# A change to a kernel

A Trainium2 kernel in raw Bass. Each change is traced through the code before it is run; then its result is given, and at the end why.

## The inputs

From the reference program:

~~~python
kernel_name = 'mk_adj_preln_d2_adj_r2_0d8f07'
~~~

The reference program's inputs, by name, type and shape:

~~~text
x: float32 [64, 128, 512]
adj: int32 [64, 128, 128]
L0_gnn_weight: float32 [512, 512]
L0_gnn_wq: float32 [512, 512]
L0_gnn_wk: float32 [512, 512]
L1_gnn_Wq: float32 [512, 512]
L1_gnn_bq: float32 [512]
L1_gnn_Wk: float32 [512, 512]
L1_gnn_bk: float32 [512]
L1_gnn_Wv: float32 [512, 512]
L1_gnn_bv: float32 [512]
L1_gnn_Wo: float32 [512, 512]
L1_gnn_bo: float32 [512]
~~~

## The kernel

This version passes the check below. Parts that the changes do not touch are left out, as marked.

~~~python
from contextlib import ExitStack
import concourse.bass as bass
from concourse import mybir
F32 = mybir.dt.float32
F32R = mybir.dt.float32r
I32 = mybir.dt.int32
ALU = mybir.AluOpType
ACT = mybir.ActivationFunctionType
AXIS = mybir.AxisListType
P = 128
D = 512
C = D // P
HEADS = 16
DH = D // HEADS
HC = P // DH
PAIR = 2
UNITS = C * PAIR
SLOTS = 4
SCALE = float(DH) ** -0.5
EPS = 1e-5
BIG = 1e38
def graph_layers_kernel(nc, x, xT, adj, adjT, w0, wq0T, wk0T, wq1, bq1, wk1, bk1, wv1, bv1, wo1, bo1, out):
    graphs = x.shape[0]
    pairs = graphs // PAIR
# ... lines 25 to 27 left out
    out_pairs = out.rearrange("(g b) n d -> g n b d", b=PAIR)
    norm_rows = nc.dram_tensor("norm_rows", [2, PAIR, P], F32)
    ctx = ExitStack()
    with ctx:
        def sb(name, shape, dtype=F32):
            return ctx.enter_context(nc.sbuf_tensor(name, shape, dtype))
        def sem(name):
            return ctx.enter_context(nc.semaphore(name))
        def parts(name):
            return sb(name + "_hi", [P, C, D], F32R), sb(name + "_lo", [P, C, D], F32R)
# ... lines 38 to 41 left out
        v_hi, v_lo = parts("wv")
        o_hi, o_lo = parts("wo")
        bq = sb("bq", [P, C])
        bk = sb("bk", [P, C])
        bv = sb("bv", [P, C])
# ... lines 47 to 49 left out
        xs = sb("xs", [P, 2, PAIR, D])
# ... lines 51 to 69 left out
        hT1_hi = sb("hT1_hi", [P, C, PAIR, P], F32R)
        hT1_lo = sb("hT1_lo", [P, C, PAIR, P], F32R)
# ... lines 72 to 84 left out
        attT_hi = sb("attT_hi", [P, C, PAIR, P], F32R)
        attT_lo = sb("attT_lo", [P, C, PAIR, P], F32R)
        banks = ctx.enter_context(nc.psum_tensor("banks", [P, 8, D], F32))
        tr_bank = [7, 7, 4, 7, 0, 3, 6, 7]
        qk_bank = [1, 3, 6, 7]
        pv_bank = [4, 5]
        x0_bank, x1_bank, t_bank = [1, 2], [1, 2], [7, 6]
        hw_bank, v_bank, o_bank = [5, 6], [4, 5], [5, 6]
        alpha_bank = 6
        m_bank = [0, 3, 4, 5]
        last_o_bank = [1, 2]
        last_pv_bank = [5, 6]
        w0_in = [sem(f"w0_in{c}") for c in range(C)]
        wraw_in = [sem(f"wraw_in{i}") for i in range(5)]
        bias_in = sem("bias_in")
        zeros_ready = sem("zeros_ready")
        ident_zero = sem("ident_zero")
        ident_ready = sem("ident_ready")
# ... lines 103 to 109 left out
        stored = sem("stored")
# ... lines 111 to 142 left out
        bo_added = sem("bo_added")
# ... lines 144 to 146 left out
        v_done = sem("v_done")
        v_ready = sem("v_ready")
        qk_done = sem("qk_done")
        qk_ready = sem("qk_ready")
# ... lines 151 to 157 left out
        probsT_ready = sem("probsT_ready")
        pv_done = sem("pv_done")
        att_hi_ready = sem("att_hi_ready")
        att_split = sem("att_split")
        o_done = sem("o_done")
        y_ready = sem("y_ready")
        xn0 = xT_sb[:].rearrange("p c b n -> p (c b n)").rearrange("p (b d) -> p b d", b=PAIR)
        def wait(eng, semaphore, g, per_pair, more):
            value = g * per_pair + more
            if not isinstance(value, int) or value > 0:
                eng.wait_ge(semaphore, value)
        wq0T_sb = probs[:, 0:SLOTS].rearrange("p s h k -> p s (h k)")
        wk0T_sb = probs[:, SLOTS:UNITS].rearrange("p s h k -> p s (h k)")
        stage = [wq0T_sb, wk0T_sb, xs[:].rearrange("p a b d -> p (a b) d")]
        split_into = [(w_hi, w_lo), (q_hi, q_lo), (k_hi, k_lo), (v_hi, v_lo), (o_hi, o_lo)]
        W0, WQ, WK, WV, WO = range(5)
        staged = [[stage[2]], [xn1[:], v[:]], [stage[0]], [stage[1]], [stage[0]]]
        def over_pairs(eng, step):
            step(0, 0, False, True, True)
            with eng.Fori(1, pairs - 4, 2) as g:
                step(g, 1, True, True, True)
                step(g + 1, 0, True, True, True)
            step(pairs - 3, 1, True, True, True)
            step(pairs - 2, 0, True, True, False)
            step(pairs - 1, 1, True, False, False)
        def over_pairs_alike(eng, step):
            step(0, False, True, True)
            with eng.Fori(1, pairs - 2, 1) as g:
                step(g, True, True, True)
            step(pairs - 2, True, True, False)
            step(pairs - 1, True, False, False)
        block = ctx.enter_context(nc.Block())
        @block.sync
        def _(sp):
            def load_weight(i, w):
                rows = w.rearrange("(c p) o -> p c o", p=P)
                if len(staged[i]) == 1:
                    sp.dma_start(staged[i][0], rows).then_inc(wraw_in[i], 16)
                else:
                    sp.dma_start(staged[i][0], rows[:, 0:2]).then_inc(wraw_in[i], 16)
                    sp.dma_start(staged[i][1], rows[:, 2:4]).then_inc(wraw_in[i], 16)
# ... lines 199 to 207 left out
            def load_adj(n):
                wait(sp, mask_ready, n, 1, 0)
                sp.wait_ge(x_in, 16)
                sp.dma_start(adj_sb[:], adj_pairs[n]).then_inc(adj_in, 16)
                sp.dma_start(adjT_sb[:], adjT_pairs[n]).then_inc(adj_in, 16)
            def load_x(n, parity):
                wait(sp, x1_ready, n, 2, -2)
                sp.wait_ge(x_in, 16)
                sp.dma_start(x_in_sb[:, parity], x_pairs[n]).then_inc(x_in, 16)
            def load_xT(n):
                wait(sp, hT0_ready, n, 1, 0)
                sp.wait_ge(x_in, 16)
                sp.dma_start(xT_sb[:], xT[n]).then_inc(xT_in, 16)
            def write_norm(n):
                wait(sp, ln_rstd[0], n, 1, 1)
                sp.wait_ge(x_in, 16)
                sp.dma_start(norm_rows[0].rearrange("b n -> n b"), mean_var[:, 0, :, 0],
                             allow_slow_non_contiguous=True).then_inc(row_out, 16)
                sp.dma_start(norm_rows[1].rearrange("b n -> n b"), rstd[:, 0],
                             allow_slow_non_contiguous=True).then_inc(row_out, 16)
            def read_norm(n):
                wait(sp, row_out, n, 32, -32)
                sp.wait_ge(x_in, 16)
                sp.dma_start(norm_row[:].rearrange("p w b n -> p (w b n)"),
                             norm_rows.rearrange("(a w) b n -> a (w b n)", a=1).to_broadcast([P, 2 * PAIR * P])
                             ).then_inc(row_in, 16)
            def store(g, parity):
                wait(sp, y_ready, g, 2, 2)
                sp.wait_ge(x_in, 16)
                sp.dma_start(out_pairs[g], xs[:, parity]).then_inc(stored, 16)
            sp.wait_ge(x_in, 16)
            sp.dma_start(x_in_sb[:, 1], x_pairs[1]).then_inc(x_in, 16)
# ... lines 240 to 245 left out
            def step(g, parity, prev, more, more2):
                if more2:
                    load_x(g + 2, parity)
                    load_xT(g + 2)
                    load_adj(g + 2)
                    write_norm(g + 2)
                if prev:
                    store(g - 1, 1 - parity)
                if more2:
                    read_norm(g + 2)
            over_pairs(sp, step)
            for b in range(PAIR):
                sp.wait_ge(y_ready, 2 * (pairs - 1) + b + 1)
                sp.dma_start(out_pairs[pairs - 1][:, b], xs[:, (pairs - 1) % 2, b]).then_inc(stored, 16)
            sp.wait_ge(stored, 16 * (pairs + 1))
        @block.gpsimd
        def _(pool):
            pool.memset(ident[:], 0.0).then_inc(ident_zero, 1)
            pool.wait_ge(ident_zero, 1)
            pool.affine_select(out=ident[:], in_=ident[:], compare_op=ALU.not_equal, fill=1.0, base=0,
                               pattern=[[-1, P]], channel_multiplier=1).then_inc(ident_ready, 1)
            pool.memset(minus_half[:], -0.5).then_inc(exponent_ready, 1)
            pool.wait_ge(exponent_ready, 1)
            def inverse_root(n, which):
                wait(pool, ln_var[which], n, 1, 1)
                pool.tensor_tensor(rstd[:, which], var_eps[:, which], minus_half[:],
                                   ALU.pow).then_inc(ln_rstd[which], 1)
            def add_bo(n, parity, prev, ahead):
                wait(pool, xn1_ready, n, 2, 2)
                if ahead:
                    wait(pool, hT0_split, n, 1, 2)
                elif prev:
                    wait(pool, probs_ready, n, UNITS, 0)
                pool.tensor_tensor(xs[:, parity], xs[:, parity],
                                   bo[:].rearrange("p (a d) -> p a d", a=1).to_broadcast([P, PAIR, D]),
                                   ALU.add).then_inc(bo_added, 1)
            def centre(n):
                wait(pool, xT_in, n, 16, -16)
                wait(pool, row_in, n, 16, -16)
                pool.tensor_tensor(xT_sb[:].rearrange("p c b n -> p c (b n)"),
                                   xT_sb[:].rearrange("p c b n -> p c (b n)"),
                                   norm_row[:, 0:1].rearrange("p w b n -> p w (b n)").to_broadcast([P, C, PAIR * P]),
                                   ALU.subtract).then_inc(xT_centred, 1)
            inverse_root(0, 0)
            inverse_root(1, 0)
            inverse_root(0, 1)
            pool.wait_ge(bias_in, 16 * 4)
            add_bo(0, 0, False, False)
            def step(g, parity, prev, more, more2):
                if more2:
                    inverse_root(g + 2, 0)
                    centre(g + 2)
                if more:
                    inverse_root(g + 1, 1)
                if more:
                    add_bo(g + 1, 1 - parity, prev, more2)
            over_pairs(pool, step)
        @block.scalar
        def _(act):
# ... lines 305 to 308 left out
            act.dma_start(bv[:], bv1.rearrange("(c p) -> p c", p=P),
                          allow_slow_non_contiguous=True).then_inc(bias_in, 16)
            act.dma_start(bo[:], bo1.rearrange("(a d) -> a d", a=1).to_broadcast([P, D])).then_inc(bias_in, 16)
            def split_hi_weight(i):
                act.wait_ge(wraw_in[i], 16 * len(staged[i]))
                for k, raw in enumerate(staged[i]):
                    part = C // len(staged[i])
                    last = nc.scalar.activation(split_into[i][0][:, k * part:(k + 1) * part], raw, ACT.Copy)
                last.then_inc(split_hi, 1)
            def m_row(r):
                act.wait_ge(m_done, r + 1)
                nc.scalar.activation(m_hi[:, r], banks[:, m_bank[r]], ACT.Copy).then_inc(m_hi_ready, 1)
            def relu_h0(n):
                for k in range(2):
                    wait(act, t0_done, n, 2, k + 1)
                    last = nc.scalar.activation(hT0[:, 2 * k:2 * k + 2].rearrange("p c b n -> p (c b n)"),
                                                banks[:, x0_bank[k]], ACT.Relu)
                last.then_inc(hT0_ready, 1)
            def hi_h0(n):
                wait(act, hT0_ready, n, 1, 1)
                wait(act, hw_done, n, 2, 0)
                nc.scalar.activation(hT0_hi[:], hT0[:], ACT.Copy).then_inc(hT0_hi_ready, 1)
            def copy_t(n, k):
                wait(act, t_done, n, 2, k + 1)
                nc.scalar.activation(tT[:, 2 * k:2 * k + 2].rearrange("p c b n -> p (c b n)"),
                                     banks[:, t_bank[k]], ACT.Copy).then_inc(tT_ready, 1)
            def exp_alpha(n):
                wait(act, alpha_max, n, 1, 1)
                for b in range(PAIR):
                    last = nc.scalar.activation(alphaT[:, b], alphaT[:, b], ACT.Exp,
                                                bias=alpha_nmax[:, b:b + 1],
                                                accum_out=alpha_sum[:, b:b + 1])
                last.then_inc(alpha_exp, 1)
            def scale_hw(n, b):
                wait(act, alpha_ready, n, 1, 1)
                wait(act, hw_done, n, 2, b + 1)
                nc.scalar.activation(hw[:, b], banks[:, hw_bank[b]], ACT.Copy,
                                     scale=alpha_rsum[:, b:b + 1]).then_inc(hw_ready, 1)
            def relu_h1(n):
                for k in range(2):
                    wait(act, t1_done, n, 2, k + 1)
                    nc.scalar.activation(hT1_hi[:, 2 * k:2 * k + 2].rearrange("p c b n -> p (c b n)"),
                                         banks[:, x1_bank[k]], ACT.Relu).then_inc(hT1_hi_ready, 1)
            def copy_v(g, b, nth):
                wait(act, v_done, g, 2, nth + 1)
                nc.scalar.activation(v[:, b], banks[:, v_bank[b]], ACT.Copy).then_inc(v_ready, 1)
            def place_qk(g, c):
                wait(act, qk_done, g, 4, c + 1)
                nc.scalar.activation(qT[:, c].rearrange("p b n -> p (b n)"), banks[:, qk_bank[c], 0:PAIR * P],
                                     ACT.Identity, bias=bq[:, c:c + 1])
                nc.scalar.activation(kT[:, c].rearrange("p b n -> p (b n)"), banks[:, qk_bank[c], PAIR * P:],
                                     ACT.Identity, bias=bk[:, c:c + 1]).then_inc(qk_ready, 1)
            def exp_scores(g, u):
                wait(act, max_ready, g, UNITS, u + 1)
                for j in range(HC):
                    last = nc.scalar.activation(probs[:, u, j], probs[:, u, j], ACT.Exp,
                                                bias=nmax[:, u, j:j + 1], accum_out=sums[:, u, j:j + 1])
                last.then_inc(exp_ready, 1)
            def copy_probsT(g, u):
                wait(act, tr_done, g, UNITS, u + 1)
                nc.scalar.activation(probs[:, u].rearrange("p h q -> p (h q)"), banks[:, tr_bank[u]],
                                     ACT.Copy).then_inc(probsT_ready, 1)
            def att_hi(g, half):
                wait(act, pv_done, g, 2, half + 1)
                for c in (2 * half, 2 * half + 1):
                    cols = slice(c % 2 * PAIR * P, (c % 2 + 1) * PAIR * P)
                    last = nc.scalar.activation(attT_hi[:, c].rearrange("p b n -> p (b n)"),
                                                banks[:, pv_bank[half], cols], ACT.Identity, bias=bv[:, c:c + 1])
                last.then_inc(att_hi_ready, 1)
            relu_h0(0)
            for r in range(C):
# ... lines 380 to 393 left out
            copy_t(1, 1)
            act.wait_ge(bias_in, 16 * 4)
            place_qk(0, 0)
            place_qk(0, 1)
            place_qk(0, 2)
            def step(g, prev, more, more2):
                n = g + 1
                if prev and more:
                    copy_t(n, 0)
                if prev:
                    att_hi(g - 1, 0)
                    att_hi(g - 1, 1)
                exp_scores(g, 0)
                if prev and more:
                    copy_t(n, 1)
                exp_scores(g, 1)
                place_qk(g, 3)
                exp_scores(g, 2)
                copy_probsT(g, 0)
                exp_scores(g, 3)
                if more:
                    exp_alpha(n)
                if not prev:
                    scale_hw(n, 0)
                    scale_hw(n, 1)
                copy_probsT(g, 1)
                if not prev:
                    copy_probsT(g, 2)
                exp_scores(g, 4)
                if prev and more:
                    scale_hw(n, 0)
                if prev and more:
                    scale_hw(n, 1)
                if prev:
                    copy_probsT(g, 2)
                copy_probsT(g, 3)
                if not more:
                    copy_v(g, 1, 0)
                exp_scores(g, 5)
                if more:
                    copy_v(g, 0, 0)
                exp_scores(g, 6)
                if more:
                    copy_v(g, 1, 1)
                    relu_h1(n)
                if prev:
                    exp_scores(g, 7)
                if not more:
                    copy_v(g, 0, 1)
                copy_probsT(g, 4)
                copy_probsT(g, 5)
                copy_probsT(g, 6)
                if not prev:
                    exp_scores(g, 7)
                if not more:
                    att_hi(g, 0)
                if more:
                    place_qk(n, 0)
                if more2:
                    hi_h0(n + 1)
                if more:
                    place_qk(n, 1)
                copy_probsT(g, 7)
                if more:
                    place_qk(n, 2)
            over_pairs_alike(act, step)
            for c in (2, 3):
                act.wait_ge(pv_done, 2 * (pairs - 1) + c)
                nc.scalar.activation(attT_hi[:, c].rearrange("p b n -> p (b n)"),
                                     banks[:, last_pv_bank[c - 2], 0:PAIR * P], ACT.Identity,
                                     bias=bv[:, c:c + 1]).then_inc(att_hi_ready, 1)
        @block.vector
        def _(dve):
            def graph_stats(which, n, rows, b):
                if which == 1:
                    wait(dve, x1_ready, n, 2, b + 1)
                nc.vector.bn_stats(stats[:, which, b], rows[:, b]).then_inc(ln_stats[which], 1)
            def mean_var_eps(which, n):
                wait(dve, ln_stats[which], n, 2, 2)
                dve.sem_inc(stats_seen, 1)
                for b in range(PAIR):
                    nc.vector.bn_aggr(mean_var[:, which, b], stats[:, which, b]).then_inc(ln_aggr[which], 1)
                wait(dve, ln_aggr[which], n, 2, 2)
                nc.vector.tensor_scalar(var_eps[:, which].rearrange("p (b a) -> p b a", a=1),
                                        mean_var[:, which, :, 1:2], EPS, None, ALU.add).then_inc(ln_var[which], 1)
            def norm_apply(which, n, rows, xn):
                wait(dve, ln_rstd[which], n, 1, 1)
                for b in range(PAIR):
                    nc.vector.tensor_scalar(xn[:, b], rows[:, b], mean_var[:, which, b, 0:1],
                                            rstd[:, which, b:b + 1],
                                            ALU.subtract, ALU.mult).then_inc([xn0_ready, xn1_ready][which], 1)
            def norm0_stats(n, parity):
                wait(dve, x_in, n, 16, 16)
                graph_stats(0, n, x_in_sb[:, parity], 0)
                graph_stats(0, n, x_in_sb[:, parity], 1)
                mean_var_eps(0, n)
            def masks(n, parity):
                wait(dve, adj_in, n, 32, 32)
                nc.vector.tensor_scalar(edge[:], adj_sb[:], 0.0, None, ALU.not_equal).then_inc(edge_ready, 1)
                wait(dve, edge_ready, n, 1, 1)
                nc.vector.tensor_reduce(has_edge[:], edge[:], AXIS.X, ALU.max).then_inc(edge_any, 1)
                wait(dve, edge_any, n, 1, 1)
                nc.vector.reciprocal(has_edge_r[:], has_edge[:]).then_inc(edge_rec, 1)
                wait(dve, edge_rec, n, 1, 1)
                nc.vector.scalar_tensor_tensor(low[:], has_edge_r[:], -BIG, has_edge[:], ALU.mult,
                                               ALU.mult).then_inc(low_ready, 1)
                wait(dve, low_ready, n, 1, 1)
                for b in range(PAIR):
                    nc.vector.tensor_scalar(mask_add[:, parity, b], adj_sb[:, b], 0.0, low[:, b:b + 1],
                                            ALU.is_equal, ALU.mult)
                nc.vector.tensor_scalar(edgeT[:], adjT_sb[:], 0.0, None, ALU.not_equal).then_inc(mask_ready, 1)
            def split_h0(n):
                wait(dve, hT0_ready, n, 1, 1)
                nc.vector.tensor_copy(hT0_hi[:], hT0[:]).then_inc(hT0_hi_ready, 1)
                lo_h0(n)
            def scale_h0(n):
                wait(dve, xT_centred, n, 1, -1)
                wait(dve, alpha_done, n, 1, 0)
                nc.vector.scalar_tensor_tensor(
                    hT0[:].rearrange("p c b n -> p c (b n)"), xT_sb[:].rearrange("p c b n -> p c (b n)"), 0.0,
                    norm_row[:, 1:2].rearrange("p w b n -> p w (b n)").to_broadcast([P, C, PAIR * P]),
                    ALU.max, ALU.mult).then_inc(hT0_ready, 1)
            def lo_h0(n):
                wait(dve, hT0_hi_ready, n, 1, 1)
                nc.vector.tensor_tensor(hT0_lo[:], hT0[:], hT0_hi[:].bitcast(F32),
                                        ALU.subtract).then_inc(hT0_split, 1)
            def mask_alpha(n):
                wait(dve, mask_ready, n, 1, 1)
                wait(dve, alpha_done, n, 1, 1)
                nc.vector.scalar_tensor_tensor(alphaT[:].rearrange("p b n -> p (b n)"),
                                               banks[:, alpha_bank, 0:PAIR * P], 0.0,
                                               edgeT[:].rearrange("p b n -> p (b n)"),
                                               ALU.max, ALU.mult).then_inc(alpha_masked, 1)
                wait(dve, alpha_masked, n, 1, 1)
                nc.vector.tensor_reduce(alpha_nmax[:], alphaT[:], AXIS.X, ALU.max,
                                        negate=True).then_inc(alpha_max, 1)
            def alpha_sums(n):
                wait(dve, alpha_exp, n, 1, 1)
                nc.vector.reciprocal(alpha_rsum[:], alpha_sum[:]).then_inc(alpha_ready, 1)
            def residual0(n, parity, b):
                wait(dve, ao_done, n, 2, b + 1)
                wait(dve, stored, n, 16, -16)
                nc.vector.tensor_tensor(xs[:, parity, b], x_in_sb[:, parity, b], banks[:, hw_bank[b]],
                                        ALU.add).then_inc(x1_ready, 1)
            def lo_h1(n, k):
                wait(dve, hT1_hi_ready, n, 2, k + 1)
                nc.vector.scalar_tensor_tensor(
                    hT1_lo[:, 2 * k:2 * k + 2].rearrange("p c b n -> p (c b n)"), banks[:, x1_bank[k]], 0.0,
                    hT1_hi[:, 2 * k:2 * k + 2].rearrange("p c b n -> p (c b n)").bitcast(F32),
                    ALU.max, ALU.subtract).then_inc(hT1_split, 1)
            def mask_scores(g, parity, u):
                i = u % SLOTS
                b = u % PAIR
                wait(dve, score_done, g, 2, u // SLOTS + 1)
                wait(dve, pv_done, g, 2, u // SLOTS - 1)
                mask_b = mask_add[:, parity, b:b + 1].to_broadcast([P, HC, P])
                nc.vector.scalar_tensor_tensor(probs[:, u], banks[:, 0:HC, i * P:(i + 1) * P],
                                               SCALE, mask_b, ALU.mult, ALU.add).then_inc(score_masked, 1)
            def row_max(g, u):
                wait(dve, score_masked, g, UNITS, u + 1)
                nc.vector.tensor_reduce(nmax[:, u], probs[:, u], AXIS.X, ALU.max,
                                        negate=True).then_inc(max_ready, 1)
            def normalise(g, u):
                wait(dve, exp_ready, g, UNITS, u + 1)
                nc.vector.reciprocal(rsums[:, u], sums[:, u]).then_inc(rsum_ready, 1)
                wait(dve, rsum_ready, g, UNITS, u + 1)
                nc.vector.tensor_tensor(probs[:, u], probs[:, u],
                                        rsums[:, u].rearrange("p (h a) -> p h a", a=1).to_broadcast([P, HC, P]),
                                        ALU.mult).then_inc(probs_ready, 1)
            def att_lo(g, half):
                wait(dve, att_hi_ready, g, 2, half + 1)
                for c in (2 * half, 2 * half + 1):
                    cols = slice(c % 2 * PAIR * P, (c % 2 + 1) * PAIR * P)
                    last = nc.vector.scalar_tensor_tensor(attT_lo[:, c].rearrange("p b n -> p (b n)"),
                                                          banks[:, pv_bank[half], cols], bv[:, c:c + 1],
                                                          attT_hi[:, c].rearrange("p b n -> p (b n)").bitcast(F32),
                                                          ALU.add, ALU.subtract)
                last.then_inc(att_split, 1)
            def residual1(g, parity, b, bank_of):
                wait(dve, bo_added, g, 1, 1)
                wait(dve, o_done, g, 2, b + 1)
                nc.vector.tensor_tensor(xs[:, parity, b], xs[:, parity, b], banks[:, bank_of[b]],
                                        ALU.add).then_inc(y_ready, 1)
            def split_lo_weight(i):
                hi, lo = split_into[i]
# ... lines 579 to 583 left out
            def m_row(r):
                dve.wait_ge(m_hi_ready, r + 1)
                nc.vector.tensor_tensor(m_lo[:, r], banks[:, m_bank[r]], m_hi[:, r].bitcast(F32),
                                        ALU.subtract).then_inc(m_ready, 1)
            nc.vector.memset(hw[:, 0], 0.0).then_inc(zeros_ready, 1)
            norm0_stats(0, 0)
            norm_apply(0, 0, x_in_sb[:, 0], xn0)
# ... lines 591 to 617 left out
            def step(g, parity, prev, more, more2):
# ... lines 619 to 639 left out
                row_max(g, 3)
                normalise(g, 1)
                if not prev:
                    normalise(g, 2)
                    normalise(g, 3)
                if prev:
                    residual1(g - 1, 1 - parity, 0, o_bank)
                if prev and more:
                    mask_alpha(n)
                mask_scores(g, parity, 4)
                if prev:
                    normalise(g, 2)
                if not prev:
                    alpha_sums(n)
                row_max(g, 4)
# ... lines 655 to 677 left out
                else:
# ... lines 679 to 683 left out
                    if more:
                        residual0(n, 1 - parity, 1)
                        graph_stats(1, n, xs[:, 1 - parity], 0)
                        graph_stats(1, n, xs[:, 1 - parity], 1)
                        mean_var_eps(1, n)
                    row_max(g, 7)
                    if not more:
                        residual1(g - 1, 1 - parity, 1, o_bank)
                    if more:
                        norm_apply(1, n, xs[:, 1 - parity], xn1)
                    normalise(g, 5)
                    normalise(g, 6)
                    if more:
                        lo_h1(n, 0)
                        lo_h1(n, 1)
                normalise(g, 7)
                if more2:
                    scale_h0(n + 1)
                    lo_h0(n + 1)
                if not more:
                    att_lo(g, 0)
            over_pairs(dve, step)
            for c in (2, 3):
                dve.wait_ge(att_hi_ready, 2 * (pairs - 1) + c)
                nc.vector.scalar_tensor_tensor(attT_lo[:, c].rearrange("p b n -> p (b n)"),
                                               banks[:, last_pv_bank[c - 2], 0:PAIR * P], bv[:, c:c + 1],
                                               attT_hi[:, c].rearrange("p b n -> p (b n)").bitcast(F32),
                                               ALU.add, ALU.subtract).then_inc(att_split, 1)
            residual1(pairs - 1, (pairs - 1) % 2, 0, last_o_bank)
            residual1(pairs - 1, (pairs - 1) % 2, 1, last_o_bank)
        @block.tensor
        def _(pe):
            def by_rows(bank_out, hi, lo, b, weight_hi, weight_lo, first=0, end=C):
                for c in range(first, end):
                    nc.tensor.matmul(bank_out, hi[:, c, b], weight_hi[:, c], start=(c == 0), stop=False)
                    nc.tensor.matmul(bank_out, hi[:, c, b], weight_lo[:, c], start=False, stop=False)
                    last = nc.tensor.matmul(bank_out, lo[:, c, b], weight_hi[:, c], start=False,
                                            stop=(c == C - 1))
                return last
            def by_columns(region, weight_hi, weight_lo, cols, hi, lo, before=None):
                for c in range(C):
                    if before is not None:
                        before(c)
                    h_hi = hi[:, c].rearrange("p b n -> p (b n)")
                    h_lo = lo[:, c].rearrange("p b n -> p (b n)")
                    nc.tensor.matmul(region, weight_hi[:, c, cols], h_hi, start=(c == 0), stop=False)
                    nc.tensor.matmul(region, weight_hi[:, c, cols], h_lo, start=False, stop=False)
                    last = nc.tensor.matmul(region, weight_lo[:, c, cols], h_hi, start=False,
                                            stop=(c == C - 1))
                return last
            def chunk(c):
                return slice(c * P, c * P + P)
            def transpose_x(two_banks, xn, done, b):
# ... lines 737 to 742 left out
            def transpose_x0(n):
                for b in range(PAIR):
                    wait(pe, xn0_ready, n, 2, b + 1)
                    transpose_x(x0_bank, xn0, t0_done, b)
            def project_t(n, k, at_start=False, halves=(0, 1)):
                def m_row_split(r):
                    if at_start:
                        pe.wait_ge(m_ready, r + 1)
                wait(pe, hT0_split, n, 1, 1)
                if k == 0 and not at_start:
                    wait(pe, probsT_ready, n, UNITS, -UNITS)
                elif not at_start:
                    wait(pe, qk_ready, n, 4, -1)
                elif k == 1 and n == 1:
                    wait(pe, x1_ready, n, 2, 0)
# ... lines 758 to 770 left out
            def project_hw(n, b):
                wait(pe, y_ready, n, 2, b - 3)
                if b == 1:
                    wait(pe, alpha_masked, n, 1, 1)
                by_rows(banks[:, hw_bank[b]], hT0_hi, hT0_lo, b, w_hi, w_lo).then_inc(hw_done, 1)
            def alpha_hw(n, b):
                wait(pe, hw_ready, n, 2, b + 1)
                nc.tensor.matmul(banks[:, hw_bank[b]], alphaT[:, b], hw[:, b], start=True,
                                 stop=True).then_inc(ao_done, 1)
            def transpose_x1(n):
                wait(pe, score_masked, n, UNITS, 0)
                for b in range(PAIR):
                    wait(pe, xn1_ready, n, 2, b + 1)
                    transpose_x(x1_bank, xn1, t1_done, b)
            def project_q(g, c):
                def input_split(i):
                    if c == 0 and i % 2 == 0:
                        wait(pe, hT1_split, g, 2, i // 2 + 1)
                if c == 1:
                    wait(pe, probsT_ready, g, UNITS, -2)
                if c == 2:
                    wait(pe, probsT_ready, g, UNITS, -1)
                by_columns(banks[:, qk_bank[c], 0:PAIR * P], q_hi, q_lo, chunk(c), hT1_hi, hT1_lo, input_split)
            def project_k(g, c):
                by_columns(banks[:, qk_bank[c], PAIR * P:], k_hi, k_lo, chunk(c), hT1_hi, hT1_lo).then_inc(qk_done, 1)
            def project_v(g, b, more):
                if b == 0:
                    wait(pe, probsT_ready, g, UNITS, 3)
                elif more:
                    wait(pe, x1_ready, g, 2, 3)
                else:
                    wait(pe, y_ready, g, 2, -1)
                by_rows(banks[:, v_bank[b]], hT1_hi, hT1_lo, b, v_hi, v_lo).then_inc(v_done, 1)
            def scores(g, half, more):
                wait(pe, qk_ready, g, 4, 2 * half + 2)
                if half == 0:
                    wait(pe, probsT_ready, g, UNITS, -3)
                else:
                    wait(pe, score_masked, g, UNITS, SLOTS)
                for i in range(2):
                    c = 2 * half + i
                    for b in range(PAIR):
                        for j in range(HC):
                            rows = slice(DH * j, DH * j + DH)
                            last = nc.tensor.matmul(banks[:, j, chunk(i * PAIR + b)], qT[rows, c, b], kT[rows, c, b],
                                                    start=True, stop=True)
                last.then_inc(score_done, 1)
            def transpose_probs(g, u, more):
                wait(pe, probs_ready, g, UNITS, u + 1)
                if u == 0:
                    wait(pe, qk_ready, g, 4, 4)
                if u in (1, 3):
                    wait(pe, probsT_ready, g, UNITS, (u + 1) // 2)
                if u == 2:
                    wait(pe, att_split, g, 2, -1)
                if u in (4, 5):
                    wait(pe, score_masked, g, UNITS, UNITS)
                if u == 6 and more:
                    wait(pe, x1_ready, g, 2, 4)
                elif u == 6:
                    wait(pe, y_ready, g, 2, 0)
                if u == 7:
                    wait(pe, probsT_ready, g, UNITS, 4)
                for j in range(HC):
                    last = nc.tensor.transpose(banks[:, tr_bank[u], chunk(j)], probs[:, u, j], ident[:])
                last.then_inc(tr_done, 1)
            def probs_v(g, half):
                wait(pe, probsT_ready, g, UNITS, half * SLOTS + SLOTS)
                wait(pe, v_ready, g, 2, 2)
                for i in range(2):
                    for b in range(PAIR):
                        for j in range(HC):
                            head = (2 * half + i) * HC + j
                            last = nc.tensor.matmul(banks[DH * j:DH * (j + 1), pv_bank[half], chunk(i * PAIR + b)],
                                                    v[:, b, head * DH:(head + 1) * DH],
                                                    probs[:, half * SLOTS + i * PAIR + b, j], start=True, stop=True)
                last.then_inc(pv_done, 1)
            def project_o(g, b, next_alpha):
                wait(pe, att_split, g, 2, 2)
                if b == 1 and next_alpha:
                    wait(pe, alpha_masked, g, 1, 3)
                elif b == 1:
                    wait(pe, qk_ready, g, 4, min(7, 4 * (pairs - g)))
                by_rows(banks[:, o_bank[b]], attT_hi, attT_lo, b, o_hi, o_lo).then_inc(o_done, 1)
            def last_probs_v(g, c):
                wait(pe, probsT_ready, g, UNITS, c * PAIR + PAIR)
                for b in range(PAIR):
                    for j in range(HC):
                        head = c * HC + j
                        last = nc.tensor.matmul(banks[DH * j:DH * (j + 1), last_pv_bank[c - 2], chunk(b)],
                                                v[:, b, head * DH:(head + 1) * DH],
                                                probs[:, c * PAIR + b, j], start=True, stop=True)
                last.then_inc(pv_done, 1)
            def project_last_o(g, b, first, end):
                wait(pe, score_masked, g, UNITS, UNITS)
                wait(pe, att_split, g, 2, max(1, end - 1))
                last = by_rows(banks[:, last_o_bank[b]], attT_hi, attT_lo, b, o_hi, o_lo, first, end)
                if end == C:
                    last.then_inc(o_done, 1)
            pe.wait_ge(zeros_ready, 1)
            for i in range(2):
                nc.tensor.matmul(banks[:, t_bank[0]], hw[:, 0, 0:P], hw[:, 0], start=True, stop=True)
            for c in range(C):
                if c == C - 1:
# ... lines 875 to 901 left out
            def step(g, prev, more, more2):
                n = g + 1
                scores(g, 0, more)
                if prev:
                    probs_v(g - 1, 0)
                    probs_v(g - 1, 1)
                if prev and more:
                    project_t(n, 0)
                    project_t(n, 1)
                if more:
                    wait(pe, tT_ready, n, 2, 1)
                project_q(g, 3)
                project_k(g, 3)
                if prev:
                    project_o(g - 1, 0, more)
                if not prev:
                    wait(pe, qk_ready, g, 4, 3)
                if more:
                    alpha_product(n)
                if not prev:
                    project_hw(n, 0)
                transpose_probs(g, 0, more)
                scores(g, 1, more)
                if not prev:
                    project_hw(n, 1)
                transpose_probs(g, 1, more)
                if prev and more:
                    project_o(g - 1, 1, more)
                    project_hw(n, 0)
                if not more:
                    project_v(g, 1, more)
                transpose_probs(g, 2, more)
                if prev and more:
                    project_hw(n, 1)
                if more:
                    alpha_hw(n, 0)
                transpose_probs(g, 3, more)
                if more:
                    alpha_hw(n, 1)
                if not prev:
                    pe.wait_ge(split_done, WV + 1)
                if not more:
                    project_o(g - 1, 1, more)
                project_v(g, 0, more)
                if more:
                    project_v(g, 1, more)
                else:
                    transpose_probs(g, 4, more)
                if more:
                    transpose_x1(n)
                if more:
                    transpose_probs(g, 4, more)
                transpose_probs(g, 5, more)
                transpose_probs(g, 6, more)
                if not more:
                    probs_v(g, 0)
                if more:
                    project_q(n, 0)
                    project_k(n, 0)
                    project_q(n, 1)
                    project_k(n, 1)
                transpose_probs(g, 7, more)
                if more:
                    project_q(n, 2)
                    project_k(n, 2)
                if not prev:
                    pe.wait_ge(split_done, WO + 1)
            over_pairs_alike(pe, step)
            last_probs_v(pairs - 1, 2)
            last_probs_v(pairs - 1, 3)
            project_last_o(pairs - 1, 0, 0, 2)
            project_last_o(pairs - 1, 1, 0, 2)
            for b in range(PAIR):
                for c in (2, 3):
                    project_last_o(pairs - 1, b, c, c + 1)
_INS = ["x", "adj", "L0_gnn_weight", "L0_gnn_wq", "L0_gnn_wk", "L1_gnn_Wq", "L1_gnn_bq", "L1_gnn_Wk",
        "L1_gnn_bk", "L1_gnn_Wv", "L1_gnn_bv", "L1_gnn_Wo", "L1_gnn_bo"]
_TRANSPOSED = ["L0_gnn_wq", "L0_gnn_wk"]
def kernel(**inputs):
    import numpy as np
    import concourse.bacc as bacc
# ... lines 983 to 985 left out
    for name in _INS:
        a = np.ascontiguousarray(inputs[name].T if name in _TRANSPOSED else inputs[name])
        arrays[f"in_{name}"] = a
        args.append(nc.dram_tensor(f"in_{name}", a.shape, mybir.dt.from_np(a.dtype), kind="ExternalInput").ap())
        if name == "x":
            xT = np.ascontiguousarray(a.reshape(-1, PAIR, P, C, P).transpose(0, 4, 3, 1, 2))
            arrays["in_xT"] = xT
            args.append(nc.dram_tensor("in_xT", xT.shape, mybir.dt.from_np(xT.dtype), kind="ExternalInput").ap())
        if name == "adj":
            aT = np.ascontiguousarray(a.transpose(0, 2, 1))
            arrays["in_adjT"] = aT
            args.append(nc.dram_tensor("in_adjT", aT.shape, mybir.dt.from_np(aT.dtype), kind="ExternalInput").ap())
    out = nc.dram_tensor("out_x", arrays["in_x"].shape, F32, kind="ExternalOutput").ap()
# ... lines 999 to 1002 left out
~~~

## The check

Each version is built for the chip and then run in the instruction-level simulator with its race detector on. The run must end, and the outputs must be finite and agree with the reference within bounds. A version can fail by a data race, a semaphore race, a deadlock, NaN or inf, wrong values, a read of memory that it has not written, or a refusal by the build. The simulator fills memory that was never written with NaN and refuses most reads of bytes that still belong to an earlier tile.

## Change 1, to the kernel above

~~~diff
--- before.py
+++ after.py
@@ -92,6 +92,7 @@
         hw_bank, v_bank, o_bank = [5, 6], [4, 5], [5, 6]
         alpha_bank = 6
         m_bank = [0, 3, 4, 5]
+        last_step_o_bank, last_v_bank = [6, 5], [4, 6]
         last_o_bank = [1, 2]
         last_pv_bank = [5, 6]
         w0_in = [sem(f"w0_in{c}") for c in range(C)]
@@ -172,6 +173,12 @@
         split_into = [(w_hi, w_lo), (q_hi, q_lo), (k_hi, k_lo), (v_hi, v_lo), (o_hi, o_lo)]
         W0, WQ, WK, WV, WO = range(5)
         staged = [[stage[2]], [xn1[:], v[:]], [stage[0]], [stage[1]], [stage[0]]]
+        def last_att(c):
+            if c < 2:
+                return banks[:, pv_bank[0], c * PAIR * P:(c + 1) * PAIR * P]
+            return banks[:, last_pv_bank[c - 2], 0:PAIR * P]
+        def half_cols(i):
+            return slice(i * D // 2, (i + 1) * D // 2)
         def over_pairs(eng, step):
             step(0, 0, False, True, True)
             with eng.Fori(1, pairs - 4, 2) as g:
@@ -254,10 +261,13 @@
                 if more2:
                     read_norm(g + 2)
             over_pairs(sp, step)
-            for b in range(PAIR):
-                sp.wait_ge(y_ready, 2 * (pairs - 1) + b + 1)
-                sp.dma_start(out_pairs[pairs - 1][:, b], xs[:, (pairs - 1) % 2, b]).then_inc(stored, 16)
-            sp.wait_ge(stored, 16 * (pairs + 1))
+            sp.wait_ge(y_ready, 2 * (pairs - 1) + 1)
+            sp.dma_start(out_pairs[pairs - 1][:, 0], xs[:, (pairs - 1) % 2, 0]).then_inc(stored, 16)
+            for i in range(2):
+                sp.wait_ge(y_ready, 2 * (pairs - 1) + i + 2)
+                sp.dma_start(out_pairs[pairs - 1][:, 1, half_cols(i)],
+                             xs[:, (pairs - 1) % 2, 1, half_cols(i)]).then_inc(stored, 16)
+            sp.wait_ge(stored, 16 * (pairs + 2))
         @block.gpsimd
         def _(pool):
             pool.memset(ident[:], 0.0).then_inc(ident_zero, 1)
@@ -349,9 +359,9 @@
                     wait(act, t1_done, n, 2, k + 1)
                     nc.scalar.activation(hT1_hi[:, 2 * k:2 * k + 2].rearrange("p c b n -> p (c b n)"),
                                          banks[:, x1_bank[k]], ACT.Relu).then_inc(hT1_hi_ready, 1)
-            def copy_v(g, b, nth):
+            def copy_v(g, b, nth, bank_of):
                 wait(act, v_done, g, 2, nth + 1)
-                nc.scalar.activation(v[:, b], banks[:, v_bank[b]], ACT.Copy).then_inc(v_ready, 1)
+                nc.scalar.activation(v[:, b], banks[:, bank_of[b]], ACT.Copy).then_inc(v_ready, 1)
             def place_qk(g, c):
                 wait(act, qk_done, g, 4, c + 1)
                 nc.scalar.activation(qT[:, c].rearrange("p b n -> p (b n)"), banks[:, qk_bank[c], 0:PAIR * P],
@@ -428,25 +438,23 @@
                     copy_probsT(g, 2)
                 copy_probsT(g, 3)
                 if not more:
-                    copy_v(g, 1, 0)
+                    copy_v(g, 1, 0, last_v_bank)
                 exp_scores(g, 5)
                 if more:
-                    copy_v(g, 0, 0)
+                    copy_v(g, 0, 0, v_bank)
                 exp_scores(g, 6)
                 if more:
-                    copy_v(g, 1, 1)
+                    copy_v(g, 1, 1, v_bank)
                     relu_h1(n)
                 if prev:
                     exp_scores(g, 7)
                 if not more:
-                    copy_v(g, 0, 1)
+                    copy_v(g, 0, 1, last_v_bank)
                 copy_probsT(g, 4)
                 copy_probsT(g, 5)
                 copy_probsT(g, 6)
                 if not prev:
                     exp_scores(g, 7)
-                if not more:
-                    att_hi(g, 0)
                 if more:
                     place_qk(n, 0)
                 if more2:
@@ -457,10 +465,9 @@
                 if more:
                     place_qk(n, 2)
             over_pairs_alike(act, step)
-            for c in (2, 3):
-                act.wait_ge(pv_done, 2 * (pairs - 1) + c)
-                nc.scalar.activation(attT_hi[:, c].rearrange("p b n -> p (b n)"),
-                                     banks[:, last_pv_bank[c - 2], 0:PAIR * P], ACT.Identity,
+            for c in range(C):
+                act.wait_ge(pv_done, 2 * (pairs - 1) + max(1, c))
+                nc.scalar.activation(attT_hi[:, c].rearrange("p b n -> p (b n)"), last_att(c), ACT.Identity,
                                      bias=bv[:, c:c + 1]).then_inc(att_hi_ready, 1)
         @block.vector
         def _(dve):
@@ -643,7 +650,7 @@
                     normalise(g, 2)
                     normalise(g, 3)
                 if prev:
-                    residual1(g - 1, 1 - parity, 0, o_bank)
+                    residual1(g - 1, 1 - parity, 0, o_bank if more else last_step_o_bank)
                 if prev and more:
                     mask_alpha(n)
                 mask_scores(g, parity, 4)
@@ -688,7 +695,7 @@
                         mean_var_eps(1, n)
                     row_max(g, 7)
                     if not more:
-                        residual1(g - 1, 1 - parity, 1, o_bank)
+                        residual1(g - 1, 1 - parity, 1, last_step_o_bank)
                     if more:
                         norm_apply(1, n, xs[:, 1 - parity], xn1)
                     normalise(g, 5)
@@ -700,24 +707,27 @@
                 if more2:
                     scale_h0(n + 1)
                     lo_h0(n + 1)
-                if not more:
-                    att_lo(g, 0)
             over_pairs(dve, step)
-            for c in (2, 3):
-                dve.wait_ge(att_hi_ready, 2 * (pairs - 1) + c)
-                nc.vector.scalar_tensor_tensor(attT_lo[:, c].rearrange("p b n -> p (b n)"),
-                                               banks[:, last_pv_bank[c - 2], 0:PAIR * P], bv[:, c:c + 1],
+            for c in range(C):
+                dve.wait_ge(att_hi_ready, 2 * (pairs - 1) + c + 1)
+                nc.vector.scalar_tensor_tensor(attT_lo[:, c].rearrange("p b n -> p (b n)"), last_att(c),
+                                               bv[:, c:c + 1],
                                                attT_hi[:, c].rearrange("p b n -> p (b n)").bitcast(F32),
                                                ALU.add, ALU.subtract).then_inc(att_split, 1)
             residual1(pairs - 1, (pairs - 1) % 2, 0, last_o_bank)
-            residual1(pairs - 1, (pairs - 1) % 2, 1, last_o_bank)
+            for i in range(2):
+                dve.wait_ge(o_done, 2 * (pairs - 1) + i + 2)
+                y = xs[:, (pairs - 1) % 2, 1, half_cols(i)]
+                nc.vector.tensor_tensor(y, y, banks[:, last_o_bank[1], half_cols(i)], ALU.add).then_inc(y_ready, 1)
         @block.tensor
         def _(pe):
-            def by_rows(bank_out, hi, lo, b, weight_hi, weight_lo, first=0, end=C):
+            def by_rows(bank_out, hi, lo, b, weight_hi, weight_lo, first=0, end=C, before=None, cols=slice(0, D)):
                 for c in range(first, end):
-                    nc.tensor.matmul(bank_out, hi[:, c, b], weight_hi[:, c], start=(c == 0), stop=False)
-                    nc.tensor.matmul(bank_out, hi[:, c, b], weight_lo[:, c], start=False, stop=False)
-                    last = nc.tensor.matmul(bank_out, lo[:, c, b], weight_hi[:, c], start=False,
+                    if before is not None:
+                        before(c)
+                    nc.tensor.matmul(bank_out, hi[:, c, b], weight_hi[:, c, cols], start=(c == 0), stop=False)
+                    nc.tensor.matmul(bank_out, hi[:, c, b], weight_lo[:, c, cols], start=False, stop=False)
+                    last = nc.tensor.matmul(bank_out, lo[:, c, b], weight_hi[:, c, cols], start=False,
                                             stop=(c == C - 1))
                 return last
             def by_columns(region, weight_hi, weight_lo, cols, hi, lo, before=None):
@@ -800,7 +810,7 @@
                     wait(pe, x1_ready, g, 2, 3)
                 else:
                     wait(pe, y_ready, g, 2, -1)
-                by_rows(banks[:, v_bank[b]], hT1_hi, hT1_lo, b, v_hi, v_lo).then_inc(v_done, 1)
+                by_rows(banks[:, (v_bank if more else last_v_bank)[b]], hT1_hi, hT1_lo, b, v_hi, v_lo).then_inc(v_done, 1)
             def scores(g, half, more):
                 wait(pe, qk_ready, g, 4, 2 * half + 2)
                 if half == 0:
@@ -828,7 +838,7 @@
                 if u == 6 and more:
                     wait(pe, x1_ready, g, 2, 4)
                 elif u == 6:
-                    wait(pe, y_ready, g, 2, 0)
+                    wait(pe, v_ready, g, 2, 1)
                 if u == 7:
                     wait(pe, probsT_ready, g, UNITS, 4)
                 for j in range(HC):
@@ -845,15 +855,22 @@
                                                     v[:, b, head * DH:(head + 1) * DH],
                                                     probs[:, half * SLOTS + i * PAIR + b, j], start=True, stop=True)
                 last.then_inc(pv_done, 1)
-            def project_o(g, b, next_alpha):
+            def project_o(g, b):
                 wait(pe, att_split, g, 2, 2)
-                if b == 1 and next_alpha:
+                if b == 1:
                     wait(pe, alpha_masked, g, 1, 3)
-                elif b == 1:
-                    wait(pe, qk_ready, g, 4, min(7, 4 * (pairs - g)))
                 by_rows(banks[:, o_bank[b]], attT_hi, attT_lo, b, o_hi, o_lo).then_inc(o_done, 1)
+            def project_last_step_o(g, b):
+                def att_half_split(c):
+                    if c % 2 == 0:
+                        wait(pe, att_split, g, 2, c // 2 + 1 if b == 0 else 2)
+                if b == 0:
+                    wait(pe, qk_ready, pairs - 1, 4, 3)
+                by_rows(banks[:, last_step_o_bank[b]], attT_hi, attT_lo, b, o_hi, o_lo,
+                        before=att_half_split).then_inc(o_done, 1)
             def last_probs_v(g, c):
                 wait(pe, probsT_ready, g, UNITS, c * PAIR + PAIR)
+                wait(pe, y_ready, g, 2, 0)
                 for b in range(PAIR):
                     for j in range(HC):
                         head = c * HC + j
@@ -861,11 +878,11 @@
                                                 v[:, b, head * DH:(head + 1) * DH],
                                                 probs[:, c * PAIR + b, j], start=True, stop=True)
                 last.then_inc(pv_done, 1)
-            def project_last_o(g, b, first, end):
+            def project_last_o(g, b, c, cols=slice(0, D)):
                 wait(pe, score_masked, g, UNITS, UNITS)
-                wait(pe, att_split, g, 2, max(1, end - 1))
-                last = by_rows(banks[:, last_o_bank[b]], attT_hi, attT_lo, b, o_hi, o_lo, first, end)
-                if end == C:
+                wait(pe, att_split, g, 2, c + 1)
+                last = by_rows(banks[:, last_o_bank[b], cols], attT_hi, attT_lo, b, o_hi, o_lo, c, c + 1, cols=cols)
+                if c == C - 1:
                     last.then_inc(o_done, 1)
             pe.wait_ge(zeros_ready, 1)
             for i in range(2):
@@ -912,8 +929,10 @@
                     wait(pe, tT_ready, n, 2, 1)
                 project_q(g, 3)
                 project_k(g, 3)
-                if prev:
-                    project_o(g - 1, 0, more)
+                if prev and more:
+                    project_o(g - 1, 0)
+                elif prev:
+                    project_last_step_o(g - 1, 0)
                 if not prev:
                     wait(pe, qk_ready, g, 4, 3)
                 if more:
@@ -926,7 +945,7 @@
                     project_hw(n, 1)
                 transpose_probs(g, 1, more)
                 if prev and more:
-                    project_o(g - 1, 1, more)
+                    project_o(g - 1, 1)
                     project_hw(n, 0)
                 if not more:
                     project_v(g, 1, more)
@@ -941,7 +960,7 @@
                 if not prev:
                     pe.wait_ge(split_done, WV + 1)
                 if not more:
-                    project_o(g - 1, 1, more)
+                    project_last_step_o(g - 1, 1)
                 project_v(g, 0, more)
                 if more:
                     project_v(g, 1, more)
@@ -953,14 +972,14 @@
                     transpose_probs(g, 4, more)
                 transpose_probs(g, 5, more)
                 transpose_probs(g, 6, more)
-                if not more:
-                    probs_v(g, 0)
                 if more:
                     project_q(n, 0)
                     project_k(n, 0)
                     project_q(n, 1)
                     project_k(n, 1)
                 transpose_probs(g, 7, more)
+                if not more:
+                    probs_v(g, 0)
                 if more:
                     project_q(n, 2)
                     project_k(n, 2)
@@ -969,11 +988,14 @@
             over_pairs_alike(pe, step)
             last_probs_v(pairs - 1, 2)
             last_probs_v(pairs - 1, 3)
-            project_last_o(pairs - 1, 0, 0, 2)
-            project_last_o(pairs - 1, 1, 0, 2)
-            for b in range(PAIR):
+            for c in (0, 1):
+                for b in range(PAIR):
+                    project_last_o(pairs - 1, b, c)
+            for c in (2, 3):
+                project_last_o(pairs - 1, 0, c)
+            for i in range(2):
                 for c in (2, 3):
-                    project_last_o(pairs - 1, b, c, c + 1)
+                    project_last_o(pairs - 1, 1, c, half_cols(i))
 _INS = ["x", "adj", "L0_gnn_weight", "L0_gnn_wq", "L0_gnn_wk", "L1_gnn_Wq", "L1_gnn_bq", "L1_gnn_Wk",
         "L1_gnn_bk", "L1_gnn_Wv", "L1_gnn_bv", "L1_gnn_Wo", "L1_gnn_bo"]
 _TRANSPOSED = ["L0_gnn_wq", "L0_gnn_wk"]
~~~

### Trace

1. Hunks in order.
 - New tables `last_step_o_bank=[6,5]`, `last_v_bank=[4,6]`; helpers `last_att(c)` (bank 4 halves for c<2, banks 5 and 6 for c=2,3) and `half_cols(i)`.
 - SP: final stores become three; `y_ready` targets +1, +2, +3; final `stored` wait is 16*(pairs+2).
 - ACT: `copy_v` takes a bank list; `att_hi(g,0)` leaves the last step; the tail does all four columns with four `att_hi_ready` increments.
 - DVE: `residual1` for pair `pairs-2` reads `last_step_o_bank`; `att_lo(g,0)` leaves; four-column tail; final residual split in halves without the `bo_added` wait.
 - PE: `by_rows` gains `before`, `cols`; `project_v` uses bank 4/6; `transpose_probs` u=6 waits on `v_ready`; `project_last_step_o`; `last_probs_v` waits on `y_ready`; `probs_v(g,0)` moves behind transpose 7; `project_last_o` goes per column.

 Let L = pairs-1. Last step: prev True, more False.

2. Order of PE in the last step: scores(L,0) (banks 0-3), probs_v(L-1,0/1) (banks 4,5), project_q/k(L,3) bank 7, last_step_o b=0 into bank 6, transpose 0 (bank 7), scores(L,1), transpose 1 (bank 7), project_v(L,1) bank 6, transpose 2 (bank 4), transpose 3 (bank 7), last_step_o b=1 bank 5, project_v(L,0) bank 4, transposes 4 (bank 0), 5 (bank 3), 6 (bank 6), 7 (bank 7), probs_v(L,0) bank 4, last_probs_v c=2 bank 5, c=3 bank 6, then last_o in banks 1 and 2.

3. Bank 6, o b=0. Its earlier user is qk_bank[2]=6, read by `place_qk(L,2)`. `wait(pe, qk_ready, pairs-1, 4, 3)` needs 4L+3, which is place_qk(L,2) done. ACT issues that at the end of step L-1, so it arrives. Alpha bank 6 and hw_bank[1]=6 users (residual0 of pair L) were followed by project_q(L,2), already on PE, so their ordering precedes. Transpose 6 of step L-1 likewise precedes project_q(L,2), with its probsT wait at -1. Closed.
 The `att_half_split` waits: b=0, c=0 wants 2(L-1)+1, c=2 wants 2(L-1)+2. DVE's att_lo(L-1,0/1) is in left-out lines of step, which previously satisfied project_o's `2` before transpose 0, so both fire. One att_split increment per half, each covering two columns. Correct.

4. Bank 6, v b=1. `project_v(g,1,False)` waits y_ready 2L-1: residual1(L-1,0), the reader of bank 6 under the new table. The y_ready count: two per pair, pair L-1 gives 2(L-1)+1 = 2L-1. Closed. Can it arrive? DVE residual1(L-1,0) comes after row_max(3)/normalise(1), before mask_scores 4; it waits o_done 2(L-1)+1, given by o b=0 on PE, earlier. PE then has transpose 1 before project_v; normalise(1) precedes residual1. No cycle.
 Then v_done first increment, 2L+1; ACT `copy_v(L,1,0,last_v_bank)` waits 2L+1 and reads bank 6. Match. `v_ready` becomes 2L+1. But `v` rows of pair L-1 were last read by probs_v(L-1,·), with copy_v after att_hi waits on pv_done in the same ACT step. Closed.

5. Bank 4. Transpose 2 waits att_split 2L-1 = 2(L-1)+1: att_lo(L-1,0), the last reader of bank 4; att_hi precedes it. project_v(L,0) waits probsT 8L+3, copy_probsT(L,2) done. Closed. copy_v(L,0,1) waits v_done 2L+2 and reads bank 4. probs_v(L,0) waits v_ready 2L+2 (both copies), so bank 4 is free, and probsT 8L+4.

6. Bank 5, o b=1. Previous contents: probs_v(L-1,1), read by att_hi(1) and att_lo(1). The `before` at c=0 for b=1 waits att_split 2(L-1)+2, after both readers. Closed. Residual1(L-1,1,last_step) reads bank 5, o_done 2(L-1)+2. Match.
 last_probs_v(L,2) writes bank 5 after `wait(pe, y_ready, g, 2, 0)` = 2L, residual1(L-1,1) done. Closed. That residual sits after row_max 7, which waits only score_masked 8; scores(L,1) is earlier on PE. DVE before it: mask_scores 4-7 need pv_done 2L+0 for u≥4 (u//4-1=0), already met by pair L-1; for u<4 the value is 2L-1. Normalises before it need exp and no later PE work than o b=1, as far as printed; the step's branch is partly left out. In the old order the same residual preceded transpose 6, which waited y_ready 2L, so normalises 5 and 6 came after it and nothing ahead of it needed transpose 6. No deadlock.

7. Transpose 6, bank 6. It waits `v_ready` 2L+1: copy_v(L,1,0) has read bank 6. v_ready is incremented only by ACT in order, b=1 first. Closed. Bank 6's residual read finished at step 4. last_probs_v c=3 writes bank 6 after transpose 6; needs copy_probsT(6) finished: `probsT_ready, g, UNITS, c*PAIR+PAIR` = 8L+8 for c=3. Closed. Transpose 7 on bank 7 waits probsT 8L+4, copy 3 done. It needs normalise 7, as before.
 Moving probs_v(L,0) after transpose 7: does anything before depend on its pv_done? Only ACT's former att_hi(g,0) in step, removed too, along with DVE's att_lo(g,0). ACT's copy_probsT(7) now follows without waiting pv_done. No cycle.

8. Row and quadrant question: probs_v writes start/stop=True matmuls of 32 partitions into bank 4; the stop state is as in the earlier code. New: last_o matmuls with half columns in bank 2: i=0 columns 0:256 and i=1 columns 256:512, with c=0,1 done full-width with start at c=0; half-column c=2,3 use start=False, adding to bits set by the full c=0 matmul. The Trainium skill's page on PSUM says a matmul without `first_mm` accumulates where the bit is set. Closed as to the bits. Bank 1 and bank 2 are separate, so starts do not clear each other.

9. The concurrent read: DVE's half residual i=0 reads bank 2 columns 0:256 after o_done 2L+2, the end of (b=1,i=0). But PE goes straight on with `project_last_o(L,1,2,half_cols(1))`, writing bank 2 columns 256:512. Does a wait stand between? `wait(pe, score_masked,...)` and `wait(pe, att_split, g, 2, c + 1)` are already met: i=0 passed c=3's att_split 2L+4. So nothing holds i=1's six matmuls until DVE has read columns 0:256.
 All 128 output partitions are written by the matmul (hi[:, c, b] has 128 columns) and read by the residual: same bank, same four quadrants, different columns. The page on PSUM states that two engines on one bank × quadrant at once raise `PSUM_COLLISION`, including disjoint columns, and that the rule is to guard by bank × quadrant.
 Timing: o_done fires when i=0's last matmul completes; PE has six 256-column matmuls queued right behind it. DVE's `tensor_tensor` starts within that span, or is in any case unordered with it. One possible cover is DVE being busy: before it runs `residual1(L,0)`, awaiting o_done 2L+1, that residual may delay DVE, yet no semaphore orders the two.

10. Does the passing code contain the same overlap? Previously `o_done` followed the whole of bank 2's work, and the bank 1 read overlapped bank 2 writes: different banks. Other same-bank pairs: place_qk reads after both project_q and project_k into the bank, the increment being on k. In att tail, last_att(0) and (1) read bank 4 after pv_done 2L+1, with no later write to bank 4. ACT column c+1 and DVE column c in bank 4: ACT column 1 may run while DVE `att_lo` column 0 reads bank 4. `dve.wait_ge(att_hi_ready, 2L + c + 1)` gives c=0: 2L+1, after ACT column 0; ACT's column 1 then waits only pv_done 2L+1, already met, and reads bank 4 columns 256:512 while DVE reads bank 4 columns 0:256. Two engines reading one bank × quadrant are also named a collision on that page. Compare relu_h1/lo_h1: separate banks per k, lo_h1 after hi. Old att_hi put its increment on the second column, so this read-read overlap is new as well.

11. Remaining counts: y_ready ends at 2L+3, with SP targets +1,+2,+3: match. `stored`: L full stores plus 3 = pairs+2 stores: match. att_hi_ready 2L+1..2L+4 and att_split 2L+1..2L+4: match c+1. The dropped `bo_added` wait is covered by residual1(L,0) earlier on DVE, which waits L+1. `y` in-place halves are disjoint. last_o at c=0 in bank 1 waits score_masked 8L+8; operands are same-shaped. Nothing further in the counts.

12. Ranking: certain on the printed lines are two unordered same-bank pairs: ACT column 1 against DVE column 0 on bank 4 (read against read), and PE half 1 against DVE half 0 on bank 2 (write against read). The second is firm whichever way the detector regards two reads. Values and waits otherwise agree, so no deadlock or wrong value comes earlier. The forecast is a data race of the PSUM bank conflict kind.

Verdict before the run: it fails with a data race (chance of passing: 22 in 100).

### Result

The version failed with a data race.

~~~text
PsumBankConflict: PSUM bank conflict (core 0): DVE READ(banks) and the earlier Activation READ(banks) both use PSUM bank 4, partitions 0-31, and nothing orders them: the earlier instruction is Activation instruction #2030 and engine DVE is only synchronized with Activation instructions through #2029.
Prior Instruction I-806 : ACT Activation wait:S[pv_done]>=63 out=[dt.float32r@attT_hi_set+256:[[1024, 128], [1, 256]]] in=[dt.float32@banks_set+2304:[[4096, 128], [1, 256]], dt.float32@bv_set+1:[[4, 128], [1, 1]], 1, 0] func=ActivationFunctionType.Identity  update:S[att_hi_ready]++1
Current Instruction I-1764 : DVE TensorScalarPtr wait:S[att_hi_ready]>=63 out=[dt.float32r@attT_lo_set:[[1024, 128], [1, 256]]] in=[dt.float32@banks_set+2048:[[4096, 128], [1, 256]], dt.float32@bv_set:[[4, 128], [1, 1]], dt.float32@attT_hi_set:[[1024, 128], [1, 256]]] op0=AluOpType.add reverse0=False op1=AluOpType.subtract reverse1=False apply_transpose=False is_tensor_scalar_addr=False is_scalar_tensor_tensor=True is_tensor_tensor_scan=False negate_second_output=False  update:S[att_split]++1
~~~

## Trying a fix

Step 10 found this fault: I-806 is Activation column 1 reading bank 4, I-1764 is DVE column 0, released at `att_hi_ready` 63. DVE needs 64 before bank 4. Step 9's bank 2 overlap is the same slip; giving half 1 bank 0 keeps the halves overlapped.

~~~diff
--- before.py
+++ after.py
@@ -94,5 +94,5 @@
         m_bank = [0, 3, 4, 5]
         last_step_o_bank, last_v_bank = [6, 5], [4, 6]
-        last_o_bank = [1, 2]
+        last_o_bank, last_half_bank = [1], [2, 0]
         last_pv_bank = [5, 6]
         w0_in = [sem(f"w0_in{c}") for c in range(C)]
@@ -710,5 +710,5 @@
             over_pairs(dve, step)
             for c in range(C):
-                dve.wait_ge(att_hi_ready, 2 * (pairs - 1) + c + 1)
+                dve.wait_ge(att_hi_ready, 2 * (pairs - 1) + max(2, c + 1))
                 nc.vector.scalar_tensor_tensor(attT_lo[:, c].rearrange("p b n -> p (b n)"), last_att(c),
                                                bv[:, c:c + 1],
@@ -719,5 +719,5 @@
                 dve.wait_ge(o_done, 2 * (pairs - 1) + i + 2)
                 y = xs[:, (pairs - 1) % 2, 1, half_cols(i)]
-                nc.vector.tensor_tensor(y, y, banks[:, last_o_bank[1], half_cols(i)], ALU.add).then_inc(y_ready, 1)
+                nc.vector.tensor_tensor(y, y, banks[:, last_half_bank[i], half_cols(i)], ALU.add).then_inc(y_ready, 1)
         @block.tensor
         def _(pe):
@@ -879,8 +879,8 @@
                                                 probs[:, c * PAIR + b, j], start=True, stop=True)
                 last.then_inc(pv_done, 1)
-            def project_last_o(g, b, c, cols=slice(0, D)):
+            def project_last_o(g, b, c, bank, cols=slice(0, D)):
                 wait(pe, score_masked, g, UNITS, UNITS)
                 wait(pe, att_split, g, 2, c + 1)
-                last = by_rows(banks[:, last_o_bank[b], cols], attT_hi, attT_lo, b, o_hi, o_lo, c, c + 1, cols=cols)
+                last = by_rows(banks[:, bank, cols], attT_hi, attT_lo, b, o_hi, o_lo, c, c + 1, cols=cols)
                 if c == C - 1:
                     last.then_inc(o_done, 1)
@@ -990,11 +990,12 @@
             last_probs_v(pairs - 1, 3)
             for c in (0, 1):
-                for b in range(PAIR):
-                    project_last_o(pairs - 1, b, c)
+                project_last_o(pairs - 1, 0, c, last_o_bank[0])
+                for i in range(2):
+                    project_last_o(pairs - 1, 1, c, last_half_bank[i], half_cols(i))
             for c in (2, 3):
-                project_last_o(pairs - 1, 0, c)
+                project_last_o(pairs - 1, 0, c, last_o_bank[0])
             for i in range(2):
                 for c in (2, 3):
-                    project_last_o(pairs - 1, 1, c, half_cols(i))
+                    project_last_o(pairs - 1, 1, c, last_half_bank[i], half_cols(i))
 _INS = ["x", "adj", "L0_gnn_weight", "L0_gnn_wq", "L0_gnn_wk", "L1_gnn_Wq", "L1_gnn_bq", "L1_gnn_Wk",
         "L1_gnn_bk", "L1_gnn_Wv", "L1_gnn_bv", "L1_gnn_Wo", "L1_gnn_bo"]
~~~

DVE now starts on bank 4 after both Activation reads, and its read of bank 2 meets no later matmul. Bank 0 is free: `score_masked` covers the mask reads, and PE has waited for all eight `probsT_ready` counts. Each half starts its own bank at column 0, and increments keep their counts. The remaining risk is an overlap in left-out lines or a fault hidden behind this one; a pass is likely. Chance of passing: 86 in 100.

The patched version passed the check.

The pass confirms that the two edits together satisfy the check; the patched version was not run on a chip. It cures the fault: `max(2, c + 1)` puts DVE's reads of bank 4 behind both Activation reads, and the halves now lie in banks 2 and 0. It gives up one overlap, DVE's column 0 with Activation's column 1. No run tested the bank 0 hunks alone, so they are not proven necessary by a run.

## Why change 1 failed

The rule comes from the message and from the Trainium skill's PSUM page: two engines in one bank × quadrant at once collide, reads against reads and disjoint columns included.

In the passing kernel `att_hi` incremented only after both columns (`last.then_inc`), so `att_lo` followed both reads. A chip would be harmed whenever the reads overlap: the page measured ScalarE-read with VectorE-read raising the error, with wrong data mostly returned.

The trace in hindsight. The forecast was right, and step 10 decided it. The result settles step 12's doubt about two reads: the checker objects to them. Step 9's fault is sound by the code, but no run shows it, since the failing run named only bank 4 and the patched version mends both places at once. Step 3 (where `att_lo` runs for the previous pair) and step 6 (the branch before the residual) rested partly on left-out lines.

To carry over. When one increment covering several reads of a PSUM bank is split into one per piece, check that the producer's next access to the same bank and 32-partition quadrant is ordered against the consumer's; disjoint columns and read-only access do not excuse a missing order, while different quadrants or different banks need none.
